# A change to a kernel

A Trainium2 kernel in raw Bass. Each change is traced through the code before it is run; then its result is given, and at the end why.

## The inputs

The reference program's inputs, by name, type and shape:

~~~text
x: float32 [2, 1024, 256]
ctx_1024: float32 [2, 77, 256]
L0_attn_g1: float32 [256]
L0_attn_Wq: float32 [1024, 256]
L0_attn_Wkv: float32 [128, 256]
L0_attn_Wout: float32 [256, 1024]
L0_attn_g2: float32 [256]
L0_xattn_W_q: float32 [256, 256]
L0_xattn_b_q: float32 [256]
L0_xattn_W_k: float32 [256, 256]
L0_xattn_b_k: float32 [256]
L0_xattn_W_v: float32 [256, 256]
L0_xattn_b_v: float32 [256]
L0_xattn_W_out: float32 [256, 256]
L0_xattn_b_out: float32 [256]
L0_ffn_w_router: float32 [256, 4]
L0_ffn_w_v: float32 [4, 256, 2048]
L0_ffn_w_proj: float32 [4, 1024, 256]
~~~

## The kernel

This version passes the check below. Parts that the changes do not touch are left out, as marked.

~~~python
import itertools
from contextlib import ExitStack
import concourse.bass as bass
from concourse import mybir
F32 = mybir.dt.float32
F32R = mybir.dt.float32r
I32 = mybir.dt.int32
ACT = mybir.ActivationFunctionType
ALU = mybir.AluOpType
AX = mybir.AxisListType
P = 128
BATCH, SEQ, DIM = 2, 1024, 256
TOKENS = BATCH * SEQ
TILES = TOKENS // P
TPB = SEQ // P
CH = DIM // P
HEADS, DH = 16, 64
GROUPS = 4
HPG = HEADS // GROUPS
QKV = HEADS * DH + 2 * DH
NQ = 3
QB = QKV // NQ
QH = (HEADS + 2) // 2
CTX, CPAD = 77, 80
XH, XD = 16, 16
HK = XH * CPAD
HKC = HK // P
HALF = HKC // CH
SB = 4 * CTX
EXP, HID = 4, 1024
SORTED = TOKENS // P + EXP - 1
ROW = DIM + 1
EPS = 1e-5
SIM_SCALE = 16.0
MASKED = -64.0
RING = 4
KV = TPB + 2
XS = 5
WB = 3
STAGES = [
    ("heads_out", 3, -1, 1), ("probs_turn", 0, -3, 1), ("q_norm", 0, 1, 2), ("probs_turn", 1, -3, 2),
    ("z2_turn", 0, -2, 3), ("q_norm", 1, 1, 3), ("out_turn", 0, -1, 5.5), ("probs_turn", 2, -3, 4),
    ("out_turn", 1, -1, 6.5), ("xq", 0, -2, 6), ("k_double", 0, 1, 4), ("v_parts", 0, 1, 5), ("q_turn", 0, 1, 7), ("q_low", 0, 1, 8),
    ("q_turn", 1, 1, 11), ("q_low", 1, 1, 12), ("q_turn", 2, 1, 14), ("q_low", 2, 1, 15),
    ("probs_v", 0, -3, 7), ("out_proj", 0, -1, 10), ("norm_x", 0, 2, 7), ("heads_out", 0, 0, 9),
    ("scores", 0, -2, 10), ("z_turn", 0, 2, 11), ("xa_norm", 0, -1, 13),
    ("scores", 1, -2, 12), ("xo_turn", 0, -3, 14), ("scores", 2, -2, 15),
    ("x1_stats", 0, -1, 16), ("probs_exp", 0, -2, 15), ("heads_out", 1, 0, 17),
    ("scores", 3, -2, 18), ("z2_norm", 0, -1, 20), ("qkv", 0, 2, 19), ("probs_exp", 1, -2, 19),
    ("xattn_out", 0, -3, 20), ("qkv", 1, 2, 21), ("probs_sum", 0, -2, 21),
    ("qkv_squares", 0, 2, 22), ("qkv", 2, 2, 23), ("probs_sum", 1, -2, 22), ("x2_norm", 0, -3, 23),
    ("qkv_squares", 1, 2, 24), ("logits", 0, -3, 24), ("heads_out", 2, 0, 25), ("logits", 1, -3, 26),
    ("qkv_sums", 0, 2, 26), ("logits", 2, -3, 27), ("qkv_sums", 1, 2, 28), ("logits", 3, -3, 29),
]
STAGES = [(name, part, shift, (at + 0.01 * n) / 33) for n, (name, part, shift, at) in enumerate(STAGES)]
X_PARTS = [(0, 2), (2, TPB), (TPB, TILES)]
ONCE = [("kv", 0, -2, 6, 0), ("kv", 1, -2, 6, 0), ("kv", 2, -2, 7, 0), ("kv", 3, -2, 7, 0),
        ("stats", 1, -2, 7, 0), ("blocks", 0, -1, 7, 0), ("stats", 2, 3, 3, 0), ("blocks", 0, 4, 3, 1)]
ONCE += [("v_turn", n, slot, 5 + n, b) for b, slot in ((0, 0), (1, 5)) for n in range(3)]
READER = {
    "kv": ["dve"] * 4, "z_turn": ["act"], "qkv": ["act"] * 3, "q_turn": ["dve"] * 3,
    "heads_out": ["dve"] * 4, "out_turn": ["act"] * 2, "out_proj": ["dve"], "z2_turn": ["act"],
    "xq": ["act"], "scores": ["dve"] * 4, "probs_turn": ["act"] * 3, "probs_v": ["dve"], "xo_turn": ["act"],
    "xattn_out": ["dve"], "v_turn": ["act"] * 3,
}
LN = 4
AHEAD = 3
LATER = {"pe": 0, "dve": 2, "act": 3, "pool": 3}
AT_THE_END = {"xattn_out": 0.61, "x2_norm": 0.70, "logits": 0.72}
UNITS = 2 * EXP * CH
EARLY = [("weights_high", 0, TILES - 1, 24), ("weights_low", 0, TILES - 1, 27)]
EARLY += [("weights_high", 1, TILES, 0), ("weights_low", 1, TILES, 1), ("weights_high", 2, TILES, 1), ("weights_low", 2, TILES, 2),
          ("weights_high", 3, TILES, 4), ("weights_low", 3, TILES, 5), ("weights_high", 4, TILES, 6), ("weights_low", 4, TILES, 7)]
EARLY += [("weights_high", 5, TILES + 1, 1), ("weights_low", 5, TILES + 1, 2), ("weights_high", 6, TILES + 1, 3),
          ("weights_low", 6, TILES + 1, 4), ("weights_high", 7, TILES + 1, 5), ("weights_low", 7, TILES + 1, 6)]
EARLY += [("weights_high", 8, TILES + 2, 0), ("weights_low", 8, TILES + 2, 0), ("weights_high", 9, TILES + 2, 2),
          ("weights_low", 9, TILES + 2, 3)]
EARLY_UNITS = 10
RAW = 4
IDLE_POSITIONS = 8
MIN_POSITIONS = 8
FIRST_SLOT, LAST_SLOT = -2, TILES - 1 + 3
def plan_steps():
    steps, start = [], []
    for t in range(TILES):
        for g in range(GROUPS):
            start.append(len(steps))
            steps += [(t, g, j) for j in range(t % TPB + 1)]
    start.append(len(steps))
    return steps, start
def lows_early(here):
    owed = []
    for stages in here:
        n = 0
        while n < len(stages):
            name, part, t = stages[n]
            if name in READER:
                for entry in owed:
                    entry[1] += 1
                for key, _ in [entry for entry in owed if entry[1] >= WB]:
                    for later in here:
                        if key in later:
                            later.remove(key)
                    n = stages.index((name, part, t))
                    stages.insert(n, key)
                    n += 1
                owed = [entry for entry in owed if entry[1] < WB]
                if name == "q_turn":
                    owed.append([("q_low", part, t), 0])
            elif name == "q_low":
                owed = [entry for entry in owed if entry[0] != (name, part, t)]
            n += 1
def plan_side(start, freed):
    positions, side = [], []
    counts = {e: sum(1 for q, _ in freed if q == e) for e in ("act", "dve")}
    turned = {}
    def fill(name, part, t):
        if name == "q_low":
            counts["dve"] += 1
            freed[turned[part, t]] = ("dve", counts["dve"])
        if name not in READER:
            return None
        if name == "q_turn":
            turned[part, t] = len(freed)
            freed.append(None)
            return len(freed) - 1
        e = READER[name][part]
        counts[e] += 1
        freed.append((e, counts[e]))
        return len(freed) - 1
    for slot in range(FIRST_SLOT, LAST_SLOT + 1):
        if 0 <= slot < TILES:
            own = range(start[GROUPS * slot], start[GROUPS * (slot + 1)])
            ks = []
            most = len(own) - AHEAD
            for n, k in enumerate(own[:most]):
                ks += [k] + [None] * (max(most, MIN_POSITIONS - AHEAD) * (n + 1) // most - len(ks) - 1)
            ks += own[most:]
        else:
            ks = [None] * IDLE_POSITIONS
        here = [[] for _ in ks]
        placed = []
        for name, part, shift, at in STAGES:
            n = int(at * len(ks))
            if name == "heads_out" and shift == 0 and 0 <= slot < TILES:
                n = max(n, ks.index(start[GROUPS * slot + part + 1] - 1) + 2)
                n = min(n, len(ks) - 1)
            if slot > TILES and name in AT_THE_END:
                at = AT_THE_END[name]
                n = int(at * len(ks))
            if name == "heads_out" and part == 3:
                n = 1
            if name == "out_turn":
                n = max(n, 1)
            placed.append((n, at, name, part, slot + shift))
        for n, at, name, part, t in sorted(placed):
            if not 0 <= t < TILES:
                continue
            here[n].append((name, part, t))
        for name, n, its_slot, at in EARLY:
            if slot == its_slot:
                here[at].append((name, n, TILES))
        for name, n, its_slot, at, b in ONCE:
            if slot == its_slot:
                here[at].append((name, n, b))
        if slot == -1:
            ks += [None] * max(LATER.values())
            here += [[] for _ in range(max(LATER.values()))]
        lows_early(here)
        positions += ks
        side += [[(name, part, t, fill(name, part, t)) for name, part, t in stages] for stages in here]
    return positions, side
def build(nc, x, wqkv_t, wout_t, g1, g2, ctx_t, xwq_t, xwk_t, xwv_t, xwout_t, biases, xbout,
          wr_t, w_v, w_proj, out):
    steps, group_start = plan_steps()
    N_STEPS = len(steps)
    freed = []
    positions, side = plan_side(group_start, freed)
    group_end = {group_start[n + 1] - 1: n for n in range(len(group_start) - 1)}
    job_of = {(name, part, t): job for here in side for name, part, t, job in here}
    N_SIDE = len(freed)
    x_rows = x.rearrange("(t p) d -> p t d", p=P)
    with ExitStack() as keep:
        def sem(name):
            return keep.enter_context(nc.semaphore(name))
        def sb(ctx, name, shape, dt=F32):
            return ctx.enter_context(nc.sbuf_tensor(name, shape, dt))
# ... lines 188 to 191 left out
        xall = sb(keep, "xall", [P, TILES, ROW])
        ident = sb(keep, "ident", [P, P])
        half = sb(keep, "half", [P, HEADS + 2])
        logits = sb(keep, "logits", [P, TILES, EXP])
# ... lines 196 to 200 left out
        early = ExitStack()
# ... lines 202 to 247 left out
        xa = sb(early, "xa", [P, DIM])
        xc = sb(early, "xc", [P, DIM])
        z2 = sb(early, "z2", [P, DIM])
        z3 = sb(early, "z3", [P, DIM])
        junk = sb(early, "junk", [P, DIM])
        wrb = sb(early, "wrb", [P, EXP, DIM])
        g2b = sb(early, "g2b", [P, DIM])
        boutb = sb(early, "boutb", [P, DIM])
        st2 = sb(early, "st2", [P, 6])
        mv2 = sb(early, "mv2", [P, LN, 2])
        ri2 = sb(early, "ri2", [P, LN, 1])
        rs2 = sb(early, "rs2", [P, LN, 1])
        rl = sb(early, "rl", [P, HPG])
        mx = sb(early, "mx", [P, XH])
        sm = sb(early, "sm", [P, XH])
# ... lines 263 to 289 left out
        end = sb(late, "end", [P, EXP + 1])
# ... lines 291 to 297 left out
        S = [keep.enter_context(nc.psum_tensor(f"S{n}", [P, 512], F32)) for n in range(AHEAD)]
        O = [keep.enter_context(nc.psum_tensor(f"O{n}", [P, 512], F32)) for n in range(2)]
        W = [keep.enter_context(nc.psum_tensor(f"W{n}", [P, 512], F32)) for n in range(WB)]
        HT = [W[2], S[2]]
        sorted_rows = nc.dram_tensor("sorted_rows", [SORTED * P, ROW], F32, kind="Internal").ap()
# ... lines 303 to 335 left out
        pv_done = sem("pv_done")
        ot_ready = sem("ot_ready")
        rl_ready = sem("rl_ready")
        ln_step = sem("ln_step")
        ln_root = sem("ln_root")
        qn_ready = sem("qn_ready")
        ln_self = sem("ln_self")
        xa_ready = sem("xa_ready")
        x1_ready = sem("x1_ready")
        xa_step = sem("xa_step")
        z2_ready = sem("z2_ready")
# ... lines 347 to 353 left out
        z3_ready = sem("z3_ready")
# ... lines 355 to 384 left out
        def halves_of(part):
            return [(slice(DH * n, DH * (n + 1)), slice(8 * part + n, 8 * part + 8, 2)) for n in range(2)]
        def freed_wait(eng, job):
            if job >= WB:
                who, n = freed[job - WB]
                eng.wait_ge(act_freed if who == "act" else dve_freed, n)
        def store(pool, n):
            pool.wait_ge(res_ready, n + 1)
            pool.indirect_dma_start(out=out, out_offset=bass.IndirectOffsetOnAxis(
                ap=xs[:, n % XS, DIM:ROW].bitcast(I32), axis=0), in_=res[:, n % 2, :], in_offset=None,
                bounds_check=TOKENS - 1, oob_is_err=False).then_inc(stored[n % 2], 16)
        def program(engine):
            for n in range(len(positions) + LATER[engine]):
                k = positions[n] if n < len(positions) else None
                m = n - LATER[engine]
                yield k, side[m] if m >= 0 else []
        def on_diagonal(k):
            return steps[k][2] == steps[k][0] % TPB
        def freed_count(name, part, t):
            return freed[job_of[name, part, t]][1]
        def job_count(name, part, t):
            return job_of[name, part, t] + 1
        @block.sync
        def _(sp):
            def load_x(n):
                lo, hi = X_PARTS[n]
                sp.dma_start(xall[:, lo:hi, 0:DIM], x_rows[:, lo:hi, :]).then_inc(x_in[n], 16)
            load_x(0)
            sp.dma_start(wk[:], xwk_t.rearrange("(c p) n -> p c n", p=P)).then_inc(kv_in, 16)
            sp.dma_start(wv[:], xwv_t.rearrange("(c p) n -> p c n", p=P)).then_inc(kv_in, 16)
            sp.dma_start(ctxs[:], ctx_t.rearrange("(c p) n -> p c n", p=P)).then_inc(kv_in, 16)
            sp.dma_start(bcol[:], biases).then_inc(kv_in, 16)
            load_x(1)
            sp.dma_start(wq2[:], xwq_t.rearrange("(c p) n -> p c n", p=P)).then_inc(wk_in, 16)
            sp.dma_start(wo2[:], xwout_t.rearrange("(c p) n -> p c n", p=P)).then_inc(wk_in, 16)
            sp.dma_start(wout[:], wout_t.rearrange("(c p) n -> p c n", p=P)).then_inc(wo_in, 16)
            sp.dma_start(g2b[:], g2.rearrange("(a n) -> a n", a=1).broadcast_to([P, DIM])).then_inc(rows_in, 16)
            sp.dma_start(boutb[:], xbout.rearrange("(a n) -> a n", a=1).broadcast_to([P, DIM])).then_inc(rows_in, 16)
            sp.dma_start(wrb[:], wr_t.rearrange("(a e) n -> a e n", a=1).broadcast_to([P, EXP, DIM])).then_inc(rows_in, 16)
            load_x(2)
            sp.wait_ge(x_in[2], 16)
            sp.wait_ge(consts, 12)
            for n in range(SORTED):
                sp.dma_start(sorted_rows[n * P:(n + 1) * P, :], pad_row[:]).then_inc(pad_out, 16)
            def load_raw(n):
                e, c, a = n // (2 * CH), n // 2 % CH, n % 2
                if n >= RAW:
                    sp.wait_ge(wlo_ready, n - RAW + 1)
                sp.dma_start(raw[:, n % RAW, :], w_v[e, c * P:(c + 1) * P, a * HID:(a + 1) * HID])\
                    .then_inc(raw_in[n % RAW], 16)
            sp.wait_ge(bd_ready, 2 * CH * BATCH)
            sp.wait_ge(side_ready, job_count("v_turn", 2, 1))
            for n in range(RAW):
                load_raw(n)
            sp.wait_ge(side_ready, job_count("q_turn", 2, TILES - 1))
            sp.wait_ge(v_ready, 2 * TILES)
            for e in range(EXP):
                sp.dma_start(wps[:, e], w_proj[e].rearrange("(c p) n -> p c n", p=P)).then_inc(ffn_w, 16)
            for n in range(RAW, UNITS):
                load_raw(n)
            sp.wait_ge(scattered, 16 * TILES)
            for n in range(SORTED):
                if n >= XS:
                    sp.wait_ge(stored[(n - XS) % 2], 16 * ((n - XS) // 2 + 1))
                sp.dma_start(xs[:, n % XS, :], sorted_rows[n * P:(n + 1) * P, :]).then_inc(xs_in[n % XS], 16)
        @block.gpsimd
        def _(pool):
            nc.gpsimd.memset(ident[:], 0.0).then_inc(consts, 1)
            nc.gpsimd.memset(tri[:], 1.0).then_inc(consts, 1)
            nc.gpsimd.memset(below[:], MASKED).then_inc(consts, 1)
            nc.gpsimd.memset(own[:], 1.0).then_inc(consts, 1)
            nc.gpsimd.memset(half[:], -0.5).then_inc(consts, 1)
            nc.gpsimd.memset(ones[:], 1.0).then_inc(consts, 1)
            nc.gpsimd.memset(pad_row[:], 0.0).then_inc(consts, 1)
            pool.wait_ge(consts, 7)
            nc.gpsimd.affine_select(out=ident[:], in_=ident[:], compare_op=ALU.not_equal, fill=1.0, base=0,
# ... lines 461 to 475 left out
            def roots_of_x(n):
                lo, hi = X_PARTS[n]
                pool.wait_ge(stats_in, n + 1)
                nc.gpsimd.tensor_tensor(rstd[:, lo:hi], rin[:, lo:hi], half[:, 0:hi - lo], ALU.pow).then_inc(rstd_ok, 1)
            roots_of_x(0)
            n_root = 0
            def root():
                nonlocal n_root
                n_root += 1
                pool.wait_ge(ln_step, n_root)
                nc.gpsimd.tensor_tensor(rs2[:, n_root % LN, :], ri2[:, n_root % LN, :], half[:, 0:1], ALU.pow).then_inc(ln_root, 1)
            for k, stages in program("pool"):
                for name, part, t, job in stages:
                    if name == "stats":
                        roots_of_x(part)
                    elif name == "qkv_sums" and part == 1:
# ... lines 492 to 494 left out
                        nc.gpsimd.tensor_tensor(rn[:, 0:HEADS + 1], ssc[:, 0:HEADS + 1], half[:, 0:HEADS + 1],
                                                ALU.pow).then_inc(rn_ready, 1)
                    elif name == "v_parts":
                        pool.wait_ge(qn_ready, 2 * t + 2)
                        if t >= KV:
                            pool.wait_ge(pv_done, group_start[GROUPS * TPB * ((t - KV) // TPB + 1)])
                        vs = t % KV
                        nc.gpsimd.tensor_copy(vhi[:, vs, 0:DH], qn[:, HEADS + 1, :]).then_inc(v_ready, 1)
                        pool.wait_ge(v_ready, 2 * t + 1)
                        nc.gpsimd.tensor_tensor(vlo[:, vs, 0:DH], qn[:, HEADS + 1, :], vhi[:, vs, 0:DH].bitcast(F32),
                                                ALU.subtract).then_inc(v_ready, 1)
                    elif name == "out_proj":
                        root()
                    elif name == "xa_norm":
                        pool.wait_ge(rows_in, 48)
                        pool.wait_ge(xa_ready, t + 1)
                        nc.gpsimd.tensor_tensor(xa[:], xa[:], g2b[:], ALU.mult).then_inc(xa_step, 1)
                        pool.wait_ge(xa_step, t + 1)
                        nc.gpsimd.tensor_tensor(xall[:, t, 0:DIM], xall[:, t, 0:DIM], xa[:], ALU.add)\
                            .then_inc(x1_ready, 1)
                    elif name == "x1_stats":
                        root()
                    elif name == "z2_norm":
                        pool.wait_ge(z2_ready, t + 1)
                        nc.gpsimd.tensor_tensor(xall[:, t, 0:DIM], xall[:, t, 0:DIM], boutb[:], ALU.add)\
                            .then_inc(x1b_ready, 1)
                    elif name == "xattn_out":
                        root()
            pool.wait_ge(pad_out, 16 * SORTED)
            pool.wait_ge(x2_ready, TILES)
            pool.wait_ge(logit_ready, TILES)
            nc.gpsimd.iota(tnum_i[:], pattern=[[1, SORTED + 1]], base=0, channel_multiplier=0).then_inc(tile_num, 1)
            pool.wait_ge(pos_ready, 1)
            for t in range(TILES):
                pool.indirect_dma_start(out=sorted_rows, out_offset=bass.IndirectOffsetOnAxis(ap=pos_i[:, t:t + 1], axis=0),
                                        in_=xall[:, t, :], in_offset=None).then_inc(scattered, 16)
            for n in range(SORTED):
                pool.wait_ge(f_step, n + 1)
                nc.gpsimd.tensor_tensor(frs[:], fri[:], half[:, 0:1], ALU.pow).then_inc(f_root, 1)
                if n >= 3:
                    store(pool, n - 3)
# ... lines 536 to 541 left out
        def _(act):
            def carry_off(G_):
                act.wait_ge(pv_done, group_start[G_ + 1])
                if G_ >= 2:
                    act.wait_ge(rl_ready, G_ - 1)
                nc.scalar.copy(oT[0:DH + 1, G_ % 2, :], O[G_ % 2][0:DH + 1, :]).then_inc(ot_ready, 1)
            def weights_high(n):
                if n == 0:
                    act.wait_ge(side_ready, job_count("qkv", NQ - 1, TILES - 1))
                elif n < 8:
                    act.wait_ge(pv_done, N_STEPS)
                elif n < 11:
                    act.wait_ge(side_ready, job_count("out_proj", 0, TILES - 1))
                elif n < 13:
                    act.wait_ge(side_ready, job_count("scores", 3, TILES - 1))
                act.wait_ge(raw_in[n % RAW], 16 * (n // RAW + 1))
                nc.scalar.copy(whl[:, n, 0, :], raw[:, n % RAW, :]).then_inc(whi_ready, 1)
            act.dma_start(g1c[:], g1).then_inc(w_in, 16)
            act.dma_start(wqkv[:], wqkv_t.rearrange("(c p) n -> p c n", p=P)).then_inc(w_in, 16)
            for n, (k, stages) in enumerate(program("act")):
# ... lines 562 to 572 left out
                for name, part, t, job in stages:
# ... lines 574 to 637 left out
                    elif name == "probs_turn":
# ... lines 639 to 642 left out
                        nc.scalar.copy(pT[:, 4 * part:4 * part + c, :].rearrange("p c q -> p (c q)"),
                                       W[job % WB][:, 0:c * P]).then_inc(act_freed, 1)
            act.wait_ge(act_freed, max(n for e, n in freed if e == "act"))
            act.wait_ge(pe_ready, 2 * TILES)
            act.wait_ge(qth_ready, 5 * TILES)
# ... lines 648 to 653 left out
            def rows_high(n):
                act.wait_ge(f_turn, n + 1)
                if n >= 1:
                    act.wait_ge(up_ready, 2 * n)
                nc.scalar.copy(fzh[:].rearrange("p c n -> p (c n)"), W[0][:, 0:DIM]).then_inc(fzh_ready, 1)
            def hidden_out(n):
                for c in range(2):
                    act.wait_ge(h_turned, 2 * n + c + 1)
                    if n >= 2 and c == 0:
                        act.wait_ge(down_ready, n - 1)
                    nc.scalar.copy(hT[n % 2][:, 4 * c:4 * c + 4, :].rearrange("p c q -> p (c q)"), HT[c][:]).then_inc(hT_ready, 1)
# ... lines 665 to 675 left out
            hidden_out(SORTED - 1)
        @block.vector
        def _(dve):
            n_ln = 0
            n_used = 0
            n_self = 0
            def own_step(ins):
                nonlocal n_self
                n_self += 1
                ins.then_inc(ln_self, 1)
                dve.wait_ge(ln_self, n_self)
            def root_of(src):
                nonlocal n_ln
                n_ln += 1
                n = n_ln % LN
                own_step(nc.vector.bn_stats(st2[:], src))
                own_step(nc.vector.bn_aggr(mv2[:, n, :], st2[:]))
                if n_ln > LN:
                    dve.wait_ge(ln_root, n_ln - LN)
                nc.vector.tensor_scalar(ri2[:, n, :], mv2[:, n, 1:2], EPS, None, ALU.add).then_inc(ln_step, 1)
            def normed(out_, src):
                nonlocal n_used
                n_used += 1
                dve.wait_ge(ln_root, n_used)
                return nc.vector.tensor_scalar(out_, src, mv2[:, n_used % LN, 0:1], rs2[:, n_used % LN, :],
                                               ALU.subtract, ALU.mult)
            def weights_low(n):
                dve.wait_ge(whi_ready, n + 1)
                nc.vector.tensor_tensor(whl[:, n, 1, :], raw[:, n % RAW, :], whl[:, n, 0, :].bitcast(F32),
                                        ALU.subtract).then_inc(wlo_ready, 1)
# ... lines 706 to 711 left out
            def statistics(n):
                lo, hi = X_PARTS[n]
                dve.wait_ge(x_in[n], 16)
                for t in range(lo, hi):
                    nc.vector.bn_stats(stat[:, t, :], xall[:, t, 0:DIM]).then_inc(stats_ok, 1)
                for t in range(lo, hi):
                    dve.wait_ge(stats_ok, t + lo + 1)
                    nc.vector.bn_aggr(mv[:, t, :], stat[:, t, :]).then_inc(stats_ok, 1)
                dve.wait_ge(stats_ok, 2 * hi)
                nc.vector.tensor_scalar(rin[:, lo:hi], mv[:, lo:hi, 1], 1.0 + EPS, EPS * EPS, ALU.mult, ALU.add)\
                    .then_inc(stats_in, 1)
            def blocks(b):
                for m in range(CH):
                    for dst, src in ((kbd, m), (vbd, CH + m)):
                        nc.vector.tensor_tensor(dst[:, b, m], own[:], kvT[:, src, b, :].unsqueeze(1).broadcast_to([P, 8, CPAD]),
                                                ALU.mult).then_inc(bd_ready, 1)
# ... lines 728 to 736 left out
            for k, stages in program("dve"):
# ... lines 738 to 744 left out
                for name, part, t, job in stages:
# ... lines 746 to 788 left out
                    elif name == "q_low":
                        bank = W[job_of["q_turn", part, t] % WB]
                        if part < 2:
                            for n, (rows, heads) in enumerate(halves_of(part)):
                                other = slice(DH, P) if n == 0 else slice(0, DH)
                                dve.wait_ge(qth_ready, 5 * t + 2 * part + n + 1)
                                low = nc.vector.tensor_tensor(qT[t % 2][other, heads, :],
                                                              bank[rows, :].rearrange("p (h q) -> p h q", q=P),
                                                              qT[t % 2][rows, heads, :].bitcast(F32), ALU.subtract)
                                low.then_inc(dve_freed if n else qtl_ready, 1)
                        else:
                            dve.wait_ge(qth_ready, 5 * t + 5)
                            nc.vector.tensor_tensor(kT[:, t % KV, 1, :], bank[:, 0:P], kT[:, t % KV, 0, :].bitcast(F32),
                                                    ALU.subtract).then_inc(dve_freed, 1)
                    elif name == "heads_out":
                        dve.wait_ge(side_ready, job + 1)
                        src = W[job % WB][:, 0:HPG * (DH + 1)].rearrange("p (h d) -> p h d", d=DH + 1)
                        if part > 0 or t > 0:
                            dve.wait_ge(dve_freed, freed_count("heads_out", (part - 1) % GROUPS, t if part else t - 1))
                        nc.vector.reciprocal(rl[:], src[:, :, DH]).then_inc(rl_ready, 1)
                        dve.wait_ge(rl_ready, GROUPS * t + part + 1)
                        if t >= 2 and part == 0:
                            dve.wait_ge(side_ready, job_count("out_turn", 1, t - 2))
                        nc.vector.tensor_tensor(
                            on[t % 2][:, part * DIM:(part + 1) * DIM].rearrange("p (h d) -> p h d", d=DH),
                            src[:, :, 0:DH], rl[:].unsqueeze(2).broadcast_to([P, HPG, DH]), ALU.mult)\
                            .then_inc(dve_freed, 1)
                    elif name == "out_proj":
                        dve.wait_ge(side_ready, job + 1)
                        if t >= 1:
                            dve.wait_ge(xa_ready, t)
                        nc.vector.tensor_copy(xc[:], W[job % WB][:, 0:DIM]).then_inc(dve_freed, 1)
                        dve.wait_ge(dve_freed, freed[job][1])
                        root_of(xc[:])
                    elif name == "xa_norm":
                        if t >= 1:
                            dve.wait_ge(x1_ready, t)
                        normed(xa[:], xc[:]).then_inc(xa_ready, 1)
                    elif name == "x1_stats":
                        dve.wait_ge(x1_ready, t + 1)
                        root_of(xall[:, t, 0:DIM])
                    elif name == "z2_norm":
                        if t >= 1:
                            dve.wait_ge(side_ready, job_count("z2_turn", 0, t - 1))
                        normed(z2[:], xall[:, t, 0:DIM]).then_inc(z2_ready, 1)
                    elif name == "scores":
                        dve.wait_ge(side_ready, job + 1)
                        if t >= 1 and part == 0:
                            dve.wait_ge(side_ready, job_count("probs_turn", 2, t - 1))
                        src = W[job % WB][:, 0:SB].rearrange("p (h k) -> p h k", k=CTX)
                        nc.vector.tensor_reduce(mx[:, 4 * part:4 * part + 4], src, AX.X, ALU.max).then_inc(mx_ready, 1)
                        dve.wait_ge(mx_ready, 4 * t + part + 1)
                        nc.vector.tensor_tensor(sc[:, 4 * part:4 * part + 4, 0:CTX], src,
# ... lines 842 to 854 left out
                    elif name == "probs_v":
                        dve.wait_ge(side_ready, job + 1)
                        dve.wait_ge(rsm_ready, t + 1)
                        if t >= 1:
                            dve.wait_ge(side_ready, job_count("xo_turn", 0, t - 1))
                        nc.vector.tensor_tensor(xo[:].rearrange("p (h d) -> p h d", d=XD),
                                                W[job % WB][:, 0:DIM].rearrange("p (h d) -> p h d", d=XD),
                                                rsm[:].unsqueeze(2).broadcast_to([P, XH, XD]), ALU.mult)\
                            .then_inc(dve_freed, 1)
                    elif name == "xattn_out":
# ... lines 865 to 867 left out
                            .then_inc(dve_freed, 1)
                        dve.wait_ge(dve_freed, freed[job][1])
                        dve.sem_inc(x2_ready, 1)
                        root_of(xall[:, t, 0:DIM])
                    elif name == "weights_low":
                        weights_low(part)
                    elif name == "x2_norm":
                        normed(z3[:], xall[:, t, 0:DIM]).then_inc(z3_ready, 1)
                    elif name == "logits":
                        dve.wait_ge(rows_in, 48)
                        dve.wait_ge(z3_ready, t + 1)
                        own_step(nc.vector.tensor_tensor_reduce(junk[:], z3[:], wrb[:, part, :], 1.0, 0.0, ALU.mult, ALU.add,
                                                                logits[:, t, part:part + 1]))
# ... lines 881 to 883 left out
            def r(ins):
                nonlocal n_r
                n_r += 1
                ins.then_inc(route, 1)
                dve.wait_ge(route, n_r)
# ... lines 889 to 932 left out
            def f(ins):
                nonlocal n_f
                n_f += 1
                ins.then_inc(f_self, 1)
                dve.wait_ge(f_self, n_f)
            for n in range(EARLY_UNITS, UNITS):
                weights_low(n)
            def norm_rows(n):
                src = xs[:, n % XS, 0:DIM]
                dve.wait_ge(xs_in[n % XS], 16 * (n // XS + 1))
                f(nc.vector.bn_stats(fst[:], src))
                f(nc.vector.bn_aggr(fmv[:], fst[:]))
                nc.vector.tensor_scalar(fri[:], fmv[:, 1:2], EPS, None, ALU.add).then_inc(f_step, 1)
                dve.wait_ge(f_root, n + 1)
                if n >= 1:
                    dve.wait_ge(f_turn, n)
                nc.vector.tensor_scalar(fz[:], src, fmv[:, 0:1], frs[:], ALU.subtract, ALU.mult).then_inc(fz_ready, 1)
            def rows_low(n):
                dve.wait_ge(fzh_ready, n + 1)
                nc.vector.tensor_tensor(fzl[:].rearrange("p c n -> p (c n)"), W[0][:, 0:DIM],
                                        fzh[:].rearrange("p c n -> p (c n)").bitcast(F32), ALU.subtract)\
                    .then_inc(fzT_ready, 1)
            def add_rows(n):
                dve.wait_ge(down_ready, n + 1)
                if n >= 2:
                    dve.wait_ge(stored[n % 2], 16 * (n // 2))
                nc.vector.tensor_tensor(res[:, n % 2, :], xs[:, n % XS, 0:DIM], W[1][:, 0:DIM], ALU.add)\
                    .then_inc(res_ready, 1)
# ... lines 961 to 977 left out
        def _(pe):
# ... lines 979 to 995 left out
            def values_of(k):
                t, g, j = steps[k]
                G_ = GROUPS * t + g
# ... lines 999 to 1146 left out
            def turn_rows(n):
                pe.wait_ge(fz_ready, n + 1)
                if n >= 1:
                    pe.wait_ge(fzT_ready, n)
                for c in range(CH):
                    mm = nc.tensor.transpose(W[0][:, c * P:(c + 1) * P], fz[:, c * P:(c + 1) * P], ident[:])
                mm.then_inc(f_turn, 1)
# ... lines 1154 to 1168 left out
            def turn_hidden(n):
                pe.wait_ge(h_ready, 2 * n + 2)
                for q in range(2):
                    if n >= 1:
                        pe.wait_ge(hT_ready, 2 * (n - 1) + q + 1)
                    for c in range(4):
                        mm = nc.tensor.transpose(HT[q][:, c * P:(c + 1) * P],
                                                 gate[:, n % 2, (4 * q + c) * P:(4 * q + c + 1) * P], ident[:])
                    mm.then_inc(h_turned, 1)
            def down(n, expert):
                if n >= 1:
                    pe.wait_ge(res_ready, n)
                flat = wps[:].rearrange("p e c n -> p (e c n)")
                for c in range(HID // P):
                    if c % 4 == 0:
                        pe.wait_ge(hT_ready, 2 * n + c // 4 + 1)
                    at = expert * (HID // P * DIM) + c * DIM
                    mm = nc.tensor.matmul(W[1][:, 0:DIM], hT[n % 2][:, c, :], flat[:, bass.ds(at, DIM)],
                                          start=c == 0, stop=c == HID // P - 1)
                mm.then_inc(down_ready, 1)
# ... lines 1189 to 1201 left out
ONEHOT_STEPS = 10
ROUTE_STEPS = 34
def kernel(**inputs):
# ... lines 1205 to 1228 left out
    for name, a in arrays.items():
        a = np.ascontiguousarray(a)
        feed[f"in_{name}"] = a
        args[name] = nc.dram_tensor(f"in_{name}", a.shape, mybir.dt.from_np(a.dtype), kind="ExternalInput").ap()
    out = nc.dram_tensor("out_0", (TOKENS, DIM), F32, kind="ExternalOutput").ap()
# ... lines 1234 to 1237 left out
~~~

## The check

Each version is built for the chip and then run in the instruction-level simulator with its race detector on. The run must end, and the outputs must be finite and agree with the reference within bounds. A version can fail by a data race, a semaphore race, a deadlock, NaN or inf, wrong values, a read of memory that it has not written, or a refusal by the build. The simulator fills memory that was never written with NaN and refuses most reads of bytes that still belong to an earlier tile. The race detector takes semaphore waits and drains, with what follows from them, as order. Queue order serves between TensorE's matmuls and transposes, except in the row-tile case below; on another engine it does not order a compute instruction's write after an earlier compute instruction's read, whatever the distance. It also counts as data races, when nothing orders them, two engines on one PSUM bank and 32-partition quadrant, reads included; two matmuls from different row tiles of one tiling mode into one bank and quadrant; and two Pool instructions in which different Q7 cores both read or both write the same 16 partitions, the cores being counted from each operand's start partition. A wait on an engine's compute instruction covers its earlier compute instructions. Most reads of SBUF or PSUM bytes last written under another tensor's name are refused, padding included.

## Change 1, to the kernel above

~~~diff
--- before.py
+++ after.py
@@ -38,21 +38,41 @@
 XS = 5
 WB = 3
 STAGES = [
-    ("heads_out", 3, -1, 1), ("probs_turn", 0, -3, 1), ("q_norm", 0, 1, 2), ("probs_turn", 1, -3, 2),
-    ("z2_turn", 0, -2, 3), ("q_norm", 1, 1, 3), ("out_turn", 0, -1, 5.5), ("probs_turn", 2, -3, 4),
-    ("out_turn", 1, -1, 6.5), ("xq", 0, -2, 6), ("k_double", 0, 1, 4), ("v_parts", 0, 1, 5), ("q_turn", 0, 1, 7), ("q_low", 0, 1, 8),
-    ("q_turn", 1, 1, 11), ("q_low", 1, 1, 12), ("q_turn", 2, 1, 14), ("q_low", 2, 1, 15),
-    ("probs_v", 0, -3, 7), ("out_proj", 0, -1, 10), ("norm_x", 0, 2, 7), ("heads_out", 0, 0, 9),
-    ("scores", 0, -2, 10), ("z_turn", 0, 2, 11), ("xa_norm", 0, -1, 13),
-    ("scores", 1, -2, 12), ("xo_turn", 0, -3, 14), ("scores", 2, -2, 15),
-    ("x1_stats", 0, -1, 16), ("probs_exp", 0, -2, 15), ("heads_out", 1, 0, 17),
-    ("scores", 3, -2, 18), ("z2_norm", 0, -1, 20), ("qkv", 0, 2, 19), ("probs_exp", 1, -2, 19),
-    ("xattn_out", 0, -3, 20), ("qkv", 1, 2, 21), ("probs_sum", 0, -2, 21),
-    ("qkv_squares", 0, 2, 22), ("qkv", 2, 2, 23), ("probs_sum", 1, -2, 22), ("x2_norm", 0, -3, 23),
-    ("qkv_squares", 1, 2, 24), ("logits", 0, -3, 24), ("heads_out", 2, 0, 25), ("logits", 1, -3, 26),
-    ("qkv_sums", 0, 2, 26), ("logits", 2, -3, 27), ("qkv_sums", 1, 2, 28), ("logits", 3, -3, 29),
+    ("q_norm", 0, 1, 2), ("q_norm", 1, 1, 3), ("k_double", 0, 1, 4), ("v_parts", 0, 1, 5), ("q_turn", 0, 1, 7), ("q_low", 0, 1, 8),
+    ("norm_x", 0, 2, 7), ("heads_out", 0, 0, 9), ("z_turn", 0, 2, 11), ("q_turn", 1, 1, 11), ("q_low", 1, 1, 12),
+    ("q_turn", 2, 1, 14), ("q_low", 2, 1, 15), ("heads_out", 1, 0, 17), ("qkv", 0, 2, 19), ("qkv", 1, 2, 21),
+    ("qkv_squares", 0, 2, 22), ("qkv", 2, 2, 23), ("qkv_squares", 1, 2, 24), ("heads_out", 2, 0, 25),
+    ("qkv_sums", 0, 2, 26), ("qkv_sums", 1, 2, 28),
 ]
 STAGES = [(name, part, shift, (at + 0.01 * n) / 33) for n, (name, part, shift, at) in enumerate(STAGES)]
+CHAIN = [
+    ("heads_out", 3, None, 2), ("out_turn", 0, ("heads_out", 3), 4), ("out_turn", 1, ("out_turn", 0), 1),
+    ("out_proj", 0, ("out_turn", 1), 4), ("xa_norm", 0, ("out_proj", 0), 3), ("x1_stats", 0, ("xa_norm", 0), 3),
+    ("z2_norm", 0, ("x1_stats", 0), 3), ("z2_turn", 0, ("z2_norm", 0), 3), ("xq", 0, ("z2_turn", 0), 4),
+    ("scores", 0, ("xq", 0), 4), ("scores", 1, ("scores", 0), 1), ("probs_exp", 0, ("scores", 1), 1),
+    ("scores", 2, ("scores", 1), 2), ("scores", 3, ("scores", 2), 1), ("probs_exp", 1, ("scores", 3), 1),
+    ("probs_sum", 0, ("probs_exp", 0), 2), ("probs_sum", 1, ("probs_exp", 1), 2), ("probs_turn", 0, ("probs_exp", 1), 4),
+    ("probs_turn", 1, ("probs_turn", 0), 1), ("probs_turn", 2, ("probs_turn", 1), 1), ("probs_v", 0, ("probs_turn", 2), 4),
+    ("xo_turn", 0, ("probs_v", 0), 3), ("xattn_out", 0, ("xo_turn", 0), 4), ("x2_norm", 0, ("xattn_out", 0), 3),
+] + [("logits", e, ("logits", e - 1) if e else ("x2_norm", 0), 1) for e in range(EXP)]
+HAZARDS = {
+    ("heads_out", 3): [("out_turn", 1, 2)], ("out_turn", 0): [("out_proj", 0, 1)], ("out_proj", 0): [("xa_norm", 0, 1)],
+    ("x1_stats", 0): [("z2_norm", 0, 1)], ("z2_norm", 0): [("z2_turn", 0, 1)], ("z2_turn", 0): [("xq", 0, 1)],
+    ("xq", 0): [("scores", 3, 1)], ("scores", 0): [("probs_turn", 2, 1), ("probs_sum", 1, 1)],
+    ("probs_turn", 0): [("probs_v", 0, 1)], ("probs_sum", 1): [("probs_v", 0, 1)], ("probs_v", 0): [("xo_turn", 0, 1)],
+    ("xo_turn", 0): [("xattn_out", 0, 1)], ("xattn_out", 0): [("x2_norm", 0, 1)], ("x2_norm", 0): [("logits", 3, 1)],
+}
+COST = {
+    "heads_out": (0.65, 0), "q_norm": (0.75, 0), "k_double": (0.2, 0), "q_low": (1.4, 0), "norm_x": (0.4, 0),
+    "qkv_sums": (0.8, 0), "out_proj": (1.2, 0), "xa_norm": (0.4, 0), "x1_stats": (0.8, 0), "z2_norm": (0.4, 0),
+    "scores": (1.0, 0), "probs_sum": (0.85, 0), "probs_v": (0.42, 0), "xattn_out": (1.2, 0), "x2_norm": (0.4, 0),
+    "logits": (0.47, 0), "stats": (3.0, 0), "blocks": (3.3, 0), "kv": (0.4, 0), "q_turn": (0, 1.2), "qkv": (0, 0.48),
+    "qkv_squares": (0, 0.65), "out_turn": (0, 0.6), "z_turn": (0, 0.38), "z2_turn": (0, 0.38), "xq": (0, 0.72),
+    "probs_exp": (0, 0.72), "probs_turn": (0, 0.6), "xo_turn": (0, 0.37), "v_turn": (0, 0.5), "v_parts": (0, 0),
+    "weights_high": (0, 1.04), "weights_low": (1.22, 0),
+}
+ROOM = (1.3, 1.3)
+TAIL = 90
 X_PARTS = [(0, 2), (2, TPB), (TPB, TILES)]
 ONCE = [("kv", 0, -2, 6, 0), ("kv", 1, -2, 6, 0), ("kv", 2, -2, 7, 0), ("kv", 3, -2, 7, 0),
         ("stats", 1, -2, 7, 0), ("blocks", 0, -1, 7, 0), ("stats", 2, 3, 3, 0), ("blocks", 0, 4, 3, 1)]
@@ -63,23 +83,18 @@
     "xq": ["act"], "scores": ["dve"] * 4, "probs_turn": ["act"] * 3, "probs_v": ["dve"], "xo_turn": ["act"],
     "xattn_out": ["dve"], "v_turn": ["act"] * 3,
 }
-LN = 4
+LN = 2
+KINDS = ("attention", "tokens", "router")
 AHEAD = 3
 LATER = {"pe": 0, "dve": 2, "act": 3, "pool": 3}
-AT_THE_END = {"xattn_out": 0.61, "x2_norm": 0.70, "logits": 0.72}
 UNITS = 2 * EXP * CH
-EARLY = [("weights_high", 0, TILES - 1, 24), ("weights_low", 0, TILES - 1, 27)]
-EARLY += [("weights_high", 1, TILES, 0), ("weights_low", 1, TILES, 1), ("weights_high", 2, TILES, 1), ("weights_low", 2, TILES, 2),
-          ("weights_high", 3, TILES, 4), ("weights_low", 3, TILES, 5), ("weights_high", 4, TILES, 6), ("weights_low", 4, TILES, 7)]
-EARLY += [("weights_high", 5, TILES + 1, 1), ("weights_low", 5, TILES + 1, 2), ("weights_high", 6, TILES + 1, 3),
-          ("weights_low", 6, TILES + 1, 4), ("weights_high", 7, TILES + 1, 5), ("weights_low", 7, TILES + 1, 6)]
-EARLY += [("weights_high", 8, TILES + 2, 0), ("weights_low", 8, TILES + 2, 0), ("weights_high", 9, TILES + 2, 2),
-          ("weights_low", 9, TILES + 2, 3)]
-EARLY_UNITS = 10
+EARLY = {0: None, 1: ("out_turn", 0), 2: ("out_turn", 1), 3: ("xa_norm", 0), 4: ("z2_norm", 0), 5: ("z2_turn", 0), 6: ("xq", 0),
+         7: ("probs_sum", 1), 8: ("probs_turn", 0), 9: ("probs_turn", 2), 10: ("probs_v", 0)}
+EARLY_UNITS = len(EARLY)
 RAW = 4
 IDLE_POSITIONS = 8
 MIN_POSITIONS = 8
-FIRST_SLOT, LAST_SLOT = -2, TILES - 1 + 3
+FIRST_SLOT = -2
 def plan_steps():
     steps, start = [], []
     for t in range(TILES):
@@ -128,8 +143,11 @@
         counts[e] += 1
         freed.append((e, counts[e]))
         return len(freed) - 1
-    for slot in range(FIRST_SLOT, LAST_SLOT + 1):
-        if 0 <= slot < TILES:
+    positions, placed = [], []
+    def put(at, name, part, t, order):
+        placed[at].append((t, order, name, part))
+    for slot in range(FIRST_SLOT, TILES):
+        if slot >= 0:
             own = range(start[GROUPS * slot], start[GROUPS * (slot + 1)])
             ks = []
             most = len(own) - AHEAD
@@ -138,37 +156,56 @@
             ks += own[most:]
         else:
             ks = [None] * IDLE_POSITIONS
-        here = [[] for _ in ks]
-        placed = []
-        for name, part, shift, at in STAGES:
+        first = len(positions)
+        positions += ks
+        placed += [[] for _ in ks]
+        for order, (name, part, shift, at) in enumerate(STAGES):
             n = int(at * len(ks))
-            if name == "heads_out" and shift == 0 and 0 <= slot < TILES:
+            if name == "heads_out" and slot >= 0:
                 n = max(n, ks.index(start[GROUPS * slot + part + 1] - 1) + 2)
                 n = min(n, len(ks) - 1)
-            if slot > TILES and name in AT_THE_END:
-                at = AT_THE_END[name]
-                n = int(at * len(ks))
-            if name == "heads_out" and part == 3:
-                n = 1
-            if name == "out_turn":
-                n = max(n, 1)
-            placed.append((n, at, name, part, slot + shift))
-        for n, at, name, part, t in sorted(placed):
-            if not 0 <= t < TILES:
-                continue
-            here[n].append((name, part, t))
-        for name, n, its_slot, at in EARLY:
-            if slot == its_slot:
-                here[at].append((name, n, TILES))
+            if 0 <= slot + shift < TILES:
+                put(first + n, name, part, slot + shift, order - len(STAGES))
         for name, n, its_slot, at, b in ONCE:
             if slot == its_slot:
-                here[at].append((name, n, b))
+                placed[first + at].append((TILES, len(placed[first + at]), name, n, b))
+        if slot == TILES - 1:
+            placed[first + 24].append((TILES, 0, "weights_high", 0, TILES))
+            placed[first + 27].append((TILES, 0, "weights_low", 0, TILES))
         if slot == -1:
-            ks += [None] * max(LATER.values())
-            here += [[] for _ in range(max(LATER.values()))]
-        lows_early(here)
-        positions += ks
-        side += [[(name, part, t, fill(name, part, t)) for name, part, t in stages] for stages in here]
+            positions += [None] * max(LATER.values())
+            placed += [[] for _ in range(max(LATER.values()))]
+    last = len(positions)
+    positions += [None] * TAIL
+    placed += [[] for _ in range(TAIL)]
+    load = [[sum(COST[entry[2]][e] for entry in entries) for e in range(2)] for entries in placed]
+    at_of = {}
+    for t in range(TILES):
+        end = positions.index(start[GROUPS * (t + 1)] - 1)
+        for order, (name, part, behind, lag) in enumerate(CHAIN):
+            at = end + lag if behind is None else at_of[(*behind, t)] + lag
+            if t > 0:
+                at = max(at, at_of[name, part, t - 1])
+            for other, its_part, back in HAZARDS.get((name, part), []):
+                if t >= back:
+                    at = max(at, at_of[other, its_part, t - back])
+            while at < last and name not in ("heads_out", "out_turn") and any(COST[name][e] and load[at][e] and load[at][e] + COST[name][e] > ROOM[e] for e in range(2)):
+                at += 1
+            at_of[name, part, t] = at
+            put(at, name, part, t, order)
+            for e in range(2):
+                load[at][e] += COST[name][e]
+    here = []
+    anchors = {anchor: n for n, anchor in EARLY.items() if anchor}
+    for entries in placed:
+        here.append([])
+        for entry in sorted(entries, key=lambda entry: entry[:2]):
+            name, part, t = entry[2], entry[3], entry[4] if len(entry) > 4 else entry[0]
+            here[-1].append((name, part, t))
+            if t == TILES - 1 and (name, part) in anchors:
+                here[-1] += [("weights_high", anchors[name, part], TILES), ("weights_low", anchors[name, part], TILES)]
+    lows_early(here)
+    side = [[(name, part, t, fill(name, part, t)) for name, part, t in stages] for stages in here]
     return positions, side
 def build(nc, x, wqkv_t, wout_t, g1, g2, ctx_t, xwq_t, xwk_t, xwv_t, xwout_t, biases, xbout,
           wr_t, w_v, w_proj, out):
@@ -254,9 +291,9 @@
         g2b = sb(early, "g2b", [P, DIM])
         boutb = sb(early, "boutb", [P, DIM])
         st2 = sb(early, "st2", [P, 6])
-        mv2 = sb(early, "mv2", [P, LN, 2])
-        ri2 = sb(early, "ri2", [P, LN, 1])
-        rs2 = sb(early, "rs2", [P, LN, 1])
+        mv2 = [sb(early, f"mv2{n}", [P, LN, 2]) for n in range(len(KINDS))]
+        ri2 = [sb(early, f"ri2{n}", [P, LN, 1]) for n in range(len(KINDS))]
+        rs2 = [sb(early, f"rs2{n}", [P, LN, 1]) for n in range(len(KINDS))]
         rl = sb(early, "rl", [P, HPG])
         mx = sb(early, "mx", [P, XH])
         sm = sb(early, "sm", [P, XH])
@@ -336,8 +373,8 @@
         pv_done = sem("pv_done")
         ot_ready = sem("ot_ready")
         rl_ready = sem("rl_ready")
-        ln_step = sem("ln_step")
-        ln_root = sem("ln_root")
+        ln_step = [sem(f"ln_step_{kind}") for kind in KINDS]
+        ln_root = [sem(f"ln_root_{kind}") for kind in KINDS]
         qn_ready = sem("qn_ready")
         ln_self = sem("ln_self")
         xa_ready = sem("xa_ready")
@@ -478,12 +515,10 @@
                 pool.wait_ge(stats_in, n + 1)
                 nc.gpsimd.tensor_tensor(rstd[:, lo:hi], rin[:, lo:hi], half[:, 0:hi - lo], ALU.pow).then_inc(rstd_ok, 1)
             roots_of_x(0)
-            n_root = 0
-            def root():
-                nonlocal n_root
-                n_root += 1
-                pool.wait_ge(ln_step, n_root)
-                nc.gpsimd.tensor_tensor(rs2[:, n_root % LN, :], ri2[:, n_root % LN, :], half[:, 0:1], ALU.pow).then_inc(ln_root, 1)
+            def root(kind, t):
+                pool.wait_ge(ln_step[kind], t + 1)
+                nc.gpsimd.tensor_tensor(rs2[kind][:, t % LN, :], ri2[kind][:, t % LN, :], half[:, 0:1], ALU.pow)\
+                    .then_inc(ln_root[kind], 1)
             for k, stages in program("pool"):
                 for name, part, t, job in stages:
                     if name == "stats":
@@ -504,7 +539,7 @@
                         nc.gpsimd.tensor_tensor(vlo[:, vs, 0:DH], qn[:, HEADS + 1, :], vhi[:, vs, 0:DH].bitcast(F32),
                                                 ALU.subtract).then_inc(v_ready, 1)
                     elif name == "out_proj":
-                        root()
+                        root(0, t)
                     elif name == "xa_norm":
                         pool.wait_ge(rows_in, 48)
                         pool.wait_ge(xa_ready, t + 1)
@@ -513,13 +548,13 @@
                         nc.gpsimd.tensor_tensor(xall[:, t, 0:DIM], xall[:, t, 0:DIM], xa[:], ALU.add)\
                             .then_inc(x1_ready, 1)
                     elif name == "x1_stats":
-                        root()
+                        root(1, t)
                     elif name == "z2_norm":
                         pool.wait_ge(z2_ready, t + 1)
                         nc.gpsimd.tensor_tensor(xall[:, t, 0:DIM], xall[:, t, 0:DIM], boutb[:], ALU.add)\
                             .then_inc(x1b_ready, 1)
                     elif name == "xattn_out":
-                        root()
+                        root(2, t)
             pool.wait_ge(pad_out, 16 * SORTED)
             pool.wait_ge(x2_ready, TILES)
             pool.wait_ge(logit_ready, TILES)
@@ -676,28 +711,22 @@
             hidden_out(SORTED - 1)
         @block.vector
         def _(dve):
-            n_ln = 0
-            n_used = 0
             n_self = 0
             def own_step(ins):
                 nonlocal n_self
                 n_self += 1
                 ins.then_inc(ln_self, 1)
                 dve.wait_ge(ln_self, n_self)
-            def root_of(src):
-                nonlocal n_ln
-                n_ln += 1
-                n = n_ln % LN
+            def root_of(kind, t, src):
                 own_step(nc.vector.bn_stats(st2[:], src))
-                own_step(nc.vector.bn_aggr(mv2[:, n, :], st2[:]))
-                if n_ln > LN:
-                    dve.wait_ge(ln_root, n_ln - LN)
-                nc.vector.tensor_scalar(ri2[:, n, :], mv2[:, n, 1:2], EPS, None, ALU.add).then_inc(ln_step, 1)
-            def normed(out_, src):
-                nonlocal n_used
-                n_used += 1
-                dve.wait_ge(ln_root, n_used)
-                return nc.vector.tensor_scalar(out_, src, mv2[:, n_used % LN, 0:1], rs2[:, n_used % LN, :],
+                own_step(nc.vector.bn_aggr(mv2[kind][:, t % LN, :], st2[:]))
+                if t >= LN:
+                    dve.wait_ge(ln_root[kind], t - LN + 1)
+                nc.vector.tensor_scalar(ri2[kind][:, t % LN, :], mv2[kind][:, t % LN, 1:2], EPS, None, ALU.add)\
+                    .then_inc(ln_step[kind], 1)
+            def normed(kind, t, out_, src):
+                dve.wait_ge(ln_root[kind], t + 1)
+                return nc.vector.tensor_scalar(out_, src, mv2[kind][:, t % LN, 0:1], rs2[kind][:, t % LN, :],
                                                ALU.subtract, ALU.mult)
             def weights_low(n):
                 dve.wait_ge(whi_ready, n + 1)
@@ -819,18 +848,18 @@
                             dve.wait_ge(xa_ready, t)
                         nc.vector.tensor_copy(xc[:], W[job % WB][:, 0:DIM]).then_inc(dve_freed, 1)
                         dve.wait_ge(dve_freed, freed[job][1])
-                        root_of(xc[:])
+                        root_of(0, t, xc[:])
                     elif name == "xa_norm":
                         if t >= 1:
                             dve.wait_ge(x1_ready, t)
-                        normed(xa[:], xc[:]).then_inc(xa_ready, 1)
+                        normed(0, t, xa[:], xc[:]).then_inc(xa_ready, 1)
                     elif name == "x1_stats":
                         dve.wait_ge(x1_ready, t + 1)
-                        root_of(xall[:, t, 0:DIM])
+                        root_of(1, t, xall[:, t, 0:DIM])
                     elif name == "z2_norm":
                         if t >= 1:
                             dve.wait_ge(side_ready, job_count("z2_turn", 0, t - 1))
-                        normed(z2[:], xall[:, t, 0:DIM]).then_inc(z2_ready, 1)
+                        normed(1, t, z2[:], xall[:, t, 0:DIM]).then_inc(z2_ready, 1)
                     elif name == "scores":
                         dve.wait_ge(side_ready, job + 1)
                         if t >= 1 and part == 0:
@@ -868,11 +897,11 @@
                             .then_inc(dve_freed, 1)
                         dve.wait_ge(dve_freed, freed[job][1])
                         dve.sem_inc(x2_ready, 1)
-                        root_of(xall[:, t, 0:DIM])
+                        root_of(2, t, xall[:, t, 0:DIM])
                     elif name == "weights_low":
                         weights_low(part)
                     elif name == "x2_norm":
-                        normed(z3[:], xall[:, t, 0:DIM]).then_inc(z3_ready, 1)
+                        normed(2, t, z3[:], xall[:, t, 0:DIM]).then_inc(z3_ready, 1)
                     elif name == "logits":
                         dve.wait_ge(rows_in, 48)
                         dve.wait_ge(z3_ready, t + 1)
~~~

### Trace

1. Hunks in order.
 - STAGES keeps only the per-slot work (q_norm to qkv_sums, heads_out 0..2). CHAIN, HAZARDS, COST, ROOM, TAIL are new; they place heads_out 3 to logits per tile.
 - LN goes from 4 to 2, with three KINDS. AT_THE_END and LAST_SLOT go. EARLY becomes a map of anchors, 11 units.
 - plan_side places fixed stages, then chain stages greedily, and calls lows_early once over all positions.
 - mv2, ri2, rs2 become three tensors each; ln_step, ln_root become three semaphores each.
 - root, root_of, normed take (kind, t); their callers follow.

2. LN slots. Do two slots per kind suffice for mv2?
 - Kind 0: `out_proj` t waits `xa_ready` >= t, which covers normed(0, t-1) and so normed(0, t-2), before bn_aggr rewrites slot t%2.
 - Kind 1: `z2_norm` t-1 waits side_ready of z2_turn t-2, which needs z2 of t-2. HAZARDS puts z2_norm t-1 no later than x1_stats t.
 - Kind 2: logits of t-2 wait `z3_ready` t-1, and HAZARDS keeps them before x2_norm t-1 and xattn_out t.

 Those waits close mv2.

3. ri2 and rs2.
 - ri2 is rewritten after `dve.wait_ge(ln_root[kind], t - LN + 1)`; at t=2 that is 1, so root 0 has read slot 0.
 - rs2 is written by Pool after `ln_step[kind]` >= t+1. That increment follows normed(kind, t-2) on Vector, and a wait covers the earlier instructions of that engine.
 - Each ln_step has one incrementer (Vector) and each ln_root one (Pool).
 - Tile 0 writes mv2 by bn_aggr, ri2 by tensor_scalar and rs2 by pow before normed reads mv2 and rs2.
 - Sizes: mv2 was 4·2·4 = 32 bytes and is 3·16 = 48; ri2 and rs2 go from 16 to 24 each. The growth is trivial.

4. EARLY. Unit 0 has fixed positions in the last slot and units 1..10 have anchors along the CHAIN order, so `whl` units come in sequence. `range(EARLY_UNITS, UNITS)` starts at 11. weights_high(8..10) waits side_ready of out_proj 15 and its anchors are later. This closes.

5. Does the greedy order keep every wait pointing backwards? A critical line is in `heads_out`: `if t >= 2 and part == 0: dve.wait_ge(side_ready, job_count("out_turn", 1, t - 2))`. So out_turn 1 of t-2 must be listed before heads_out 0 of t. HAZARDS has only `("heads_out", 3): [("out_turn", 1, 2)]`. Part 0 sits in STAGES at a fixed position, and out_turn can be delayed by `("out_turn", 0): [("out_proj", 0, 1)]`. out_proj is itself pushed by ROOM. The short slots 8, 9, 10 are the place to test.

6. Positions, counted with slot 6 at 0: slot 6 is 0..27, slot 7 is 28..59, slot 8 is 60..67, slot 9 is 68..75, slot 10 is 76..87. For t=10 each group has 3 steps, so heads_out 0 is at max(3, 2+2) = 4, position 80.

 Fixed Vector loads:
 - 60..67: 1.7, 1.8 (before heads_out 3 of tile 7), 2.05, 1.4, 0, 0, 1.6, 1.3.
 - 68..75: 1.7, 1.8, 1.4, 2.05, 0, 0.65, 1.6, 0.65.
 - 76..87: 0.75, 0.95, 1.8, 0, 2.05, 1.4, 0, 0.65, 0, 0.8, 1.45, 0.

7. out_proj of tile 7: tile 7 ends at 59, so heads_out 3 is at 61, out_turn at 65 and 66, out_proj nominally at 70. It costs 1.2 and a loaded position must stay within 1.3, so it needs a load of at most 0.1. From 70 to 79 only 72 and 79 start empty. Are they still empty when tile 7 is placed?

8. Tiles 5 and 6 are placed first. With tiles 3 and 4 left out, which only lightens the load:
 - Tile 5 (end -1): out_proj 11, xq 27, scores 31, 32, 36, 38, probs_sum 40 and 41, probs_v 49, xattn_out 56, x2_norm 59. Logits want 60 on: 60..63 are full, so 64, 65, then 72 and 73.
 - Tile 6 (end 27): out_proj 38 is taken and moves to 43; xa_norm 46, x1_stats 49, z2_norm 52, z2_turn 55, xq 59. scores 0 wants 63 at cost 1.0: 64, 65 and 72 hold 0.47 each, and the first fit is 79. scores 1 goes to 82, 2 to 84, 3 to 87.

9. So 72 and 79 are both taken. out_proj of tile 7 finds 82, 84, 87 taken too and lands at 88 or later. Then out_turn 0 of tile 8 is at 88 or later by its hazard, and out_turn 1 at 89 or later. heads_out 0 of tile 10 stays at 80.

10. Does this inversion block? Vector, at the stages of position 80, waits for a side_ready count that Tensor reaches only at 89 or later. Tensor meanwhile runs jobs at 80 and after: heads_out 0 (t=10), q_turn 1 and z_turn at 80, q_turn 2 at 81. The third job after heads_out 0 calls freed_wait on its W bank, `freed[job - WB]`, whose freeing is the Vector instruction behind the blocked wait. Tensor stops there, before out_turn 1 of tile 8. Each waits on the other.

11. Correction to step 8 on certainty: leaving out tiles 3 and 4 may shift which stage takes 72 or 79. Deferral is likely to remain: the backlog of about 12 units of Vector chain work per tile meets slots 8 and 9, where the fixed load already fills nearly every position, and one filled 72 plus one filled 79 is enough. A backlog that happened to leave one of them free would keep the order (at 79, out_turn 1 lands on 80 and sorts first as t=8).

12. Remaining places, briefly. heads_out 3 of t at end+2 precedes heads_out 0 of t+1, at position 2 or later of its slot: closed while its own hazard does not move it. lows_early over all positions inserts q_low before the third later job, so `freed[turned]` is filled in time. TAIL 90 covers a nominal 60 after the last tile.

13. Weighing: the LN and kind changes are ordered by the waits in steps 2 and 3. The new placement lacks a constraint for heads_out 0 after out_turn 1 two tiles back, and the short slots of the second batch break that order. The forecast is a circular wait between Vector and Tensor around tile 10.

Verdict before the run: it deadlocks (chance of passing: 22 in 100).

### Result

The version deadlocked.

~~~text
DeadlockException: Deadlock detected!
simulate(): machine quiescent with 10 timeline(s) still parked — deadlock:
  Core 0: PE waits for DVE, DVE waits for PE.
  Core 0: PE is stuck at I-10073 (Matmult, kernel.py:1089): dve_freed (Sem112) is 121 and must be >= 122. DVE I-5262 (TensorTensor, kernel.py:841) would add 1, but DVE is stuck at it; 106 more instructions would add to it.
  Core 0: DVE is stuck at I-5262 (TensorTensor, kernel.py:841): side_ready (Sem110) is 232 and must be >= 258. PE I-10073 (Matmult, kernel.py:1089) would add 1, but PE is stuck at it; 193 more instructions would add to it.
  Core 0: SP is stuck at I-93 (EventSemaphore, just before kernel.py:479): side_ready (Sem110) is 232 and must be >= 321. PE I-10073 (Matmult, kernel.py:1089) would add 1, but PE is stuck at it; 193 more instructions would add to it.
  Core 0: ACT is stuck at I-2120 (EventSemaphore, just before kernel.py:637): side_ready (Sem110) is 232 and must be >= 233. PE I-10073 (Matmult, kernel.py:1089) would add 1, but PE is stuck at it; 193 more instructions would add to it.
  Core 0: PL is stuck at I-358 (EventSemaphore, just before kernel.py:530): ssc_ready (Sem124) is 12 and must be >= 13. DVE
~~~

## Trying a fix

Steps 5 and 10 hold: DVE needs `side_ready` 258 and has 232; PE needs that blocked instruction's `dve_freed` 122. ROOM must not defer `out_proj` or `xa_norm`, on which later `out_turn` stages hang. The same slip: nothing puts `probs_sum` 1 before its tile's `probs_v`.

~~~diff
--- before.py
+++ after.py
@@ -60,5 +60,6 @@
     ("x1_stats", 0): [("z2_norm", 0, 1)], ("z2_norm", 0): [("z2_turn", 0, 1)], ("z2_turn", 0): [("xq", 0, 1)],
     ("xq", 0): [("scores", 3, 1)], ("scores", 0): [("probs_turn", 2, 1), ("probs_sum", 1, 1)],
-    ("probs_turn", 0): [("probs_v", 0, 1)], ("probs_sum", 1): [("probs_v", 0, 1)], ("probs_v", 0): [("xo_turn", 0, 1)],
+    ("probs_turn", 0): [("probs_v", 0, 1)], ("probs_sum", 1): [("probs_v", 0, 1)],
+    ("probs_v", 0): [("xo_turn", 0, 1), ("probs_sum", 1, 0)],
     ("xo_turn", 0): [("xattn_out", 0, 1)], ("xattn_out", 0): [("x2_norm", 0, 1)], ("x2_norm", 0): [("logits", 3, 1)],
 }
@@ -190,5 +191,5 @@
                 if t >= back:
                     at = max(at, at_of[other, its_part, t - back])
-            while at < last and name not in ("heads_out", "out_turn") and any(COST[name][e] and load[at][e] and load[at][e] + COST[name][e] > ROOM[e] for e in range(2)):
+            while at < last and name not in ("heads_out", "out_turn", "out_proj", "xa_norm") and any(COST[name][e] and load[at][e] and load[at][e] + COST[name][e] > ROOM[e] for e in range(2)):
                 at += 1
             at_of[name, part, t] = at
~~~

Slots have at least 8 positions, so `out_turn` 1 now stays at end+7, `out_proj` at end+11 and `xa_norm` at end+14. `heads_out` 0 two tiles on comes at end+11 or later, so the order holds. The added hazard looks up an entry already placed. Other stages may move later, towards TAIL 90, where ROOM no longer defers. A wait in left-out lines that meets the new order is the main risk; success is more likely than not. Chance of passing: 70 in 100.

The patched version passed the check.

The run confirms that keeping `out_proj` and `xa_norm` out of the `ROOM` loop removes the circular wait; the patched version was not run on a chip. The added `probs_sum` entry was not tested alone, and what raises `rsm_ready` is in left-out lines. The patch cures the order for this schedule and gives up load spreading for two stages. `HAZARDS` still has no entry or test for `heads_out` 0.

## Why change 1 failed

A wait of a fixed stage on a movable producer is safe if the producer is listed first and its engine can reach it without waiting for that fixed stage. Listed later, it closes a cycle once the producer's engine has to wait, before it reaches the producer, for the fixed stage; here the reuse of the `WB` banks makes it wait at the third job after `heads_out` 0. `STAGES` fixes `heads_out` 0, while the change lets `ROOM` push `out_turn` through the `out_proj` hazard. Before it, `out_turn` had a fixed place in its slot, with shift -1.

A chip would hang too (not run): the code's waits form the cycle, and the Trainium skill's hang-debugging page names unsatisfiable semaphore waits as a hang cause.

The trace in hindsight. Step 5 decided it, naming the `out_turn` 1 wait and the single hazard entry; step 10 gave the cycle. Step 8's positions are false. It left out tile 2 as well as tiles 3 and 4: `probs_sum` 0 and 1 of tile 2 stand at 11 and 13, so `out_proj` of tile 5 goes to 14. With all tiles placed, 72 goes to `logits` 1 of tile 4 and 79 to `xattn_out` of tile 5, and `scores` 0 of tile 6 falls after 80. Step 9's conclusion stands, since both positions are full for `out_proj` of tile 7. Step 11's doubt is settled as to the outcome: the order did invert. The message does not name the tile, but its `dve_freed` 121 fits tile 10. Apart from the added `probs_sum` entry, the patched version keeps `ROOM` and changes only which stages it applies to, which bears out that the deferral of the turn's predecessors was the fault.

To carry over. When a scheduler places some stages at fixed positions and pushes others forward greedily, list every semaphore wait between the two groups and check whether the pushed producer still precedes the fixed consumer and, in any case, that its engine can reach it without waiting for that consumer, above all in the shortest slots.
